# A change to a kernel

A Trainium2 kernel in raw Bass. Each change is traced through the code before it is run; then its result is given, and at the end why.

## The inputs

The reference program's inputs, by name, type and shape:

~~~text
x: float32 [50000, 64]
src: int32 [25000]
dst: int32 [25000]
edge_attr_64: float32 [25000, 64]
edge_type_4: int32 [25000]
L0_gnn_W_msg_w: float32 [64, 128]
L0_gnn_W_msg_b: float32 [64]
L0_gnn_W_apply_w: float32 [64, 128]
L0_gnn_W_apply_b: float32 [64]
L1_gnn_W: float32 [4, 64, 64]
L1_gnn_b: float32 [4, 64]
L1_gnn_w_ih: float32 [192, 64]
L1_gnn_w_hh: float32 [192, 64]
L1_gnn_b_ih: float32 [192]
L1_gnn_b_hh: float32 [192]
~~~

## The kernel

This version passes the check below. Parts that the changes do not touch are left out, as marked.

~~~python
import concourse.bass as bass
from concourse import mybir
from contextlib import ExitStack
F32 = mybir.dt.float32
I32 = mybir.dt.int32
BF16 = mybir.dt.bfloat16
U8 = mybir.dt.uint8
ALU = mybir.AluOpType
ACT = mybir.ActivationFunctionType
AX = mybir.AxisListType
P = 128
N = 50000
E = 25000
D = 64
NT = 4
STEPS = 5
EPS = 1e-5
ET = -(-E // P)
Q = 4
NQ = ET // Q
R = 7
NR = NQ // R
BT = N // P
NB = P * BT
TAIL = N - NB
G = 6
NG = BT // G
H = 2 * Q
HL = BT - H * (NQ - 1)
CH = 2 * R
X_RING = 5
ROWS = NB + P * ET
SKIP = 1000000
TAIL_P = E % P
def flat(ap):
    return ap.rearrange("p a b -> p (a b)")
def pipeline(eng, n, lags, back=2, tail=0):
    deep = max(lag for lag, _ in lags)
    for s in range(deep + back):
        for lag, body in lags:
            if s >= lag:
                body(s - lag)
    with eng.Fori(deep + back, n - tail) as s:
        for lag, body in lags:
            body(s - lag)
    for s in range(n - tail, n + deep):
        for lag, body in lags:
            if s - lag < n:
                body(s - lag)
class Steps:
    def __init__(self, sem, per):
        self.sem, self.per = sem, per
    def begin(self, eng, it):
        self.eng, self.it, self.done = eng, it, 0
    def mark(self, ins):
        self.done += 1
        assert self.done <= self.per
        ins.then_inc(self.sem, 1)
    def link(self, ins):
        self.mark(ins)
        self.eng.wait_ge(self.sem, self.per * self.it + self.done)
    def end(self):
        assert self.done == self.per, (self.done, self.per)
    def wait(self, eng, it, k=None):
        if isinstance(it, int) and it < 0:
            return
        eng.wait_ge(self.sem, self.per * it + (self.per if k is None else k))
def program(nc, x, edge_attr, dst_col, dst_next, dst_row, prev_last, src_col, slot_node, type_col,
            wm_t, bm, wa_t, ba, wl_t, bl, wih_t, whh_t, bih, bhh, out):
    ctx = ExitStack()
    with ctx:
        def sb(name, shape, dt=F32):
            return ctx.enter_context(nc.sbuf_tensor(name, shape, dt))
        def sem(name):
            return ctx.enter_context(nc.semaphore(name))
        node_row = nc.dram_tensor("node_row", [N, 1], I32, kind="Internal").ap()
        h0_tab = nc.dram_tensor("h0_tab", [N, D], F32, kind="Internal").ap()
        x1_tab = nc.dram_tensor("x1_tab", [ROWS, D], F32, kind="Internal").ap()
        state = [nc.dram_tensor(f"state{k}", [ROWS, D], F32, kind="Internal").ap() for k in range(STEPS)]
        def node_part(tab):
            return tab[0:NB, :].rearrange("(p t) d -> p (t d)", t=BT)
        def slot_part(tab):
            return tab[NB:ROWS, :].rearrange("(p t) d -> p (t d)", t=ET)
# ... lines 84 to 146 left out
        def carve(at, width):
            return shared[:, at * D:(at + width) * D]
        def tiles(ap, n):
            return ap.rearrange("p (n d) -> p n d", n=n)
# ... lines 151 to 157 left out
        ps = ctx.enter_context(nc.psum_tensor("ps", [P, 8, 512], F32))
# ... lines 159 to 201 left out
        def hold(eng):
            eng.sem_inc(s_held, 1)
        def gates_a():
            return ps[:, 4:6, :].rearrange("p a (t c) -> p (a t) c", c=4 * D)
        def gates_b():
            return ps[:, 6:8, :].rearrange("p a (t c) -> p (a t) c", c=4 * D)
# ... lines 208 to 210 left out
        def _(sp):
            def load(dst, src):
                consts.append(1)
                sp.dma_start(dst, src).then_inc(s_const, 16)
# ... lines 215 to 247 left out
            W = G * D
            x_v, h0_v = node_part(x), node_part(h0_tab)
            def b0_load(i):
                b0_vc.wait(sp, i - X_RING, 1)
                sp.dma_start(nring[:, bass.ds((i % X_RING) * W, W)], x_v[:, bass.ds(i * W, W)]).then_inc(b0_ld, 16)
            def b0_store_h0(i):
                b0_vb.wait(sp, i)
                sp.dma_start(h0_v[:, bass.ds(i * W, W)], flat(stage[:, :, :])).then_inc(b0_sth, 16)
            def b0_store_x1(i):
                b0_vc.wait(sp, i, 1)
                sp.dma_start(node_part(x1_tab)[:, bass.ds(i * W, W)], flat(x1b[:, :, :])).then_inc(b0_stx, 16)
            def b0_store_state(i):
                b0_vd.wait(sp, i)
                sp.dma_start(node_part(state[0])[:, bass.ds(i * W, W)], flat(hnew[:, 0:G, :])).then_inc(b0_sts, 16)
            def b0_arrived(s, n):
                if not isinstance(n, int) or n > 0:
                    sp.wait_ge(s, 16 * n)
                    hold(sp)
            pipeline(sp, NG, [(0, lambda i: b0_arrived(b0_ld, i)), (0, b0_load),
                              (2, lambda i: b0_arrived(b0_sth, i)), (2, b0_store_h0),
                              (4, lambda i: b0_arrived(b0_stx, i)), (4, b0_store_x1),
                              (5, lambda i: b0_arrived(b0_sts, i)), (5, b0_store_state)], back=7)
            C = CH * P
            def rows_in(r):
                if not isinstance(r, int) or r > 1:
                    sp.wait_ge(s_same, 2 * r - 2)
                sp.dma_start(drow[:, bass.ds((r % 2) * C, C)], dst_row[:, bass.ds(r * C, C)].to_broadcast([P, C])
                             ).then_inc(s_drow, 16)
                sp.wait_ge(s_drow, 16 * (r + 1))
                hold(sp)
# ... lines 278 to 281 left out
            V = Q * D
            def a0_load(i):
                b0_arrived(a0_ea, i)
                a0_he.wait(sp, i - 4)
                sp.dma_start(nring[:, bass.ds((i % 4) * V, V)], edge_attr[:, bass.ds(i * V, V)]).then_inc(a0_ea, 16)
            def a0_store_x1(i):
                a0_upd.wait(sp, i, 5)
                sp.dma_start(slot_part(x1_tab)[:, bass.ds(i * V, V)], flat(x1b[:, 0:Q, :])).then_inc(a0_stx, 16)
                sp.wait_ge(a0_stx, 16 * (i + 1))
                hold(sp)
            def a0_store(i):
                a0_vd.wait(sp, i)
                sp.dma_start(slot_part(state[0])[:, bass.ds(i * V, V)], h_slot[:, bass.ds(i * V, V)]).then_inc(a0_sts, 16)
                sp.wait_ge(a0_sts, 16 * (i + 1))
                hold(sp)
            sp.wait_ge(b0_sth, 16 * NG)
            b0_vd.wait(sp, NG - 1)
            pipeline(sp, NQ, [(0, a0_load), (4, a0_store_x1), (5, a0_store)], back=5)
            for k in range(STEPS):
                last = k == STEPS - 1
# ... lines 302 to 307 left out
                def cols(i):
                    w = (HL if isinstance(i, int) and i == NQ - 1 else H) * D
                    return bass.ds(i * H * D, w), w
# ... lines 311 to 323 left out
                def b_store(i):
                    it = i + k * NQ
                    if last:
                        sp.wait_ge(b_fin, i + 1)
                    else:
                        b_new.wait(sp, it)
                    c, w = cols(i)
                    sp.dma_start(dst_t[:, c], flat((fin if last else hnew)[:, :, :])[:, 0:w]).then_inc(b_st, 16)
                    sp.wait_ge(b_st, 16 * (it + 1))
                    hold(sp)
                def a_store(i):
                    it = i + k * NQ
                    a_new.wait(sp, it)
                    sp.dma_start(slot_part(state[k + 1])[:, bass.ds(i * V, V)],
                                 h_slot[:, bass.ds(i * V, V)]).then_inc(a_st, 16)
                    sp.wait_ge(a_st, 16 * (it + 1))
                    hold(sp)
                pipeline(sp, NQ, [(0, b_load), (2, b_store)] + ([] if last else [(4, a_store)]), back=6, tail=1)
            def f_load(i):
                if not isinstance(i, int):
                    sp.wait_ge(f_v, i - 3)
                sp.dma_start(nring[:, bass.ds((i % 4) * V, V)], slot_part(x1_tab)[:, bass.ds(i * V, V)]).then_inc(f_ld, 16)
                sp.wait_ge(f_ld, 16 * (i + 1))
                hold(sp)
# ... lines 348 to 354 left out
        def _(pool):
            setup = [0]
            def mark(ins):
                setup[0] += 1
                ins.then_inc(s_setup, 1)
                pool.wait_ge(s_setup, setup[0])
# ... lines 361 to 385 left out
            T = R * Q
            pool.wait_ge(s_prep, 9)
            pool.wait_ge(s_minit, 32)
            def step(ins):
                ins.then_inc(s_pool, 1)
# ... lines 391 to 419 left out
            def a0_quad_in(r, q):
                i = r * R + q
                for j in range(Q):
                    t = q * Q + j
                    pool.indirect_dma_start(out=xring[:, t * D:(t + 1) * D], out_offset=None, in_=x[:, :],
                                            in_offset=bass.IndirectOffsetOnAxis(ap=idx_st[:, 0, t:t + 1], axis=0)
                                            ).then_inc(a0_g[q], 16)
                    pool.indirect_dma_start(out=ring[:, t * D:(t + 1) * D], out_offset=None, in_=h0_tab[:, :],
                                            in_offset=bass.IndirectOffsetOnAxis(ap=idx_st[:, 1, t:t + 1], axis=0)
                                            ).then_inc(a0_g[q], 16)
            def forward(sems, q, r, per, quad_sem):
                pool.wait_ge(sems[q], per * (r + 1))
                pool.sem_inc(quad_sem, 1)
# ... lines 433 to 460 left out
                        it = r * R + q + k * NQ
                        a_stg.wait(pool, it - R)
                        hold(pool)
                        for j in range(Q):
                            t = q * Q + j
                            pool.indirect_dma_start(out=ring[:, t * D:(t + 1) * D], out_offset=None, in_=state[k][:, :],
                                                    in_offset=bass.IndirectOffsetOnAxis(ap=idx_st[:, 0, t:t + 1], axis=0)
                                                    ).then_inc(a_g[q], 16)
                        if q:
                            forward(a_g, q - 1, r + k * NR, 16 * Q, a_quad)
                    forward(a_g, R - 1, r + k * NR, 16 * Q, a_quad)
                a_round(0)
                with pool.Fori(1, NR) as r:
                    a_round(r)
                done += NR
            pool.wait_ge(b_st, 16 * NQ * STEPS)
            def f_round(r):
                step(pool.tensor_copy(idx_st[:, 0, :], own_idx[:, bass.ds(r * T, T)]))
                pool.wait_ge(s_pool, done + r + 1)
                for q in range(R):
                    pool.wait_ge(f_v, r * R + q + 1)
                    hold(pool)
                    for j in range(Q):
                        t = q * Q + j
                        pool.indirect_dma_start(out=out[:, :],
                                                out_offset=bass.IndirectOffsetOnAxis(ap=idx_st[:, 0, t:t + 1], axis=0),
                                                in_=ring[:, t * D:(t + 1) * D], in_offset=None,
                                                bounds_check=N - 1, oob_is_err=False).then_inc(f_sc[q], 16)
            f_round(0)
            with pool.Fori(1, NR) as r:
                for q in range(R):
                    pool.wait_ge(f_sc[q], 16 * Q * r)
                f_round(r)
            for q in range(R):
                pool.wait_ge(f_sc[q], 16 * Q * NR)
        @block.scalar
        def _(act):
            def copy(out_, in_):
                return nc.scalar.activation(out_, in_, ACT.Copy)
            def root(u, n, p=P):
                return nc.scalar.activation(ln_s[0:p, u, 3, 0:n], ln_s[0:p, u, 2, 0:n], ACT.Sqrt,
                                            bias=eps[0:p, :], scale=1.0 / D)
            act.wait_ge(s_setup, 24)
            act.wait_ge(s_prep, 5)
            root(0, 1, TAIL).then_inc(s_tailc, 1)
            def square(u, n):
                return nc.scalar.activation(ln_q[:, u, 0:n, :], ln_c[:, u, 0:n, :], ACT.Square)
            def one(steps, it, ins):
                steps.begin(act, it)
                steps.mark(ins())
                steps.end()
            def b0_root1(i):
                b0_vd.wait(act, i, 1)
                one(b0_rt1, i, lambda: root(1, G))
            def b0_root0(i):
                b0_vb.wait(act, i, 1)
                one(b0_rt0, i, lambda: root(0, G))
            def b0_copy(i):
                b0_tr.wait(act, i)
                b0_mm.wait(act, i - 1)
                b0_ev.begin(act, i)
                b0_ev.mark(copy(hT[0:D, 0:3 * P], ps[0:D, 0, 0:3 * P]))
                b0_ev.mark(copy(hT[0:D, 3 * P:6 * P], ps[0:D, 1, 0:3 * P]))
                b0_ev.end()
            def b0_square1(i):
                b0_vc.wait(act, i)
                b0_vd.wait(act, i - 1, 1)
                one(b0_sq1, i, lambda: square(1, G))
            def b0_square0(i):
                b0_va.wait(act, i)
                b0_vb.wait(act, i - 1, 1)
                one(b0_sq0, i, lambda: square(0, G))
            pipeline(act, NG, [(4, b0_root1), (1, b0_root0), (2, b0_copy), (3, b0_square1), (0, b0_square0)])
            b0_vd.wait(act, NG - 1)
            act.wait_ge(b0_stx, 16 * NG)
            V = Q * D
            def a0_he_in(i):
                a0_he.begin(act, i)
                act.wait_ge(a0_quad, i + 1)
                a0_p0.wait(act, i - 1)
                a0_he.mark(copy(he[:, :, 0:D], tiles(ring[:, bass.ds((i % R) * V, V)], Q)))
                act.wait_ge(a0_ea, 16 * (i + 1))
                a0_he.mark(copy(he[:, :, D:2 * D], tiles(nring[:, bass.ds((i % 4) * V, V)], Q)))
                a0_he.end()
            def a0_copy(i):
                a0_p0.wait(act, i)
                a0_p1.wait(act, i - 1)
                one(a0_ev, i, lambda: copy(heT, ps[:, 0, :]))
            def a0_hi(i):
                a0_msg.wait(act, i, 1)
                a0_p2.wait(act, i - 1, 1)
                a0_cut.begin(act, i)
                a0_cut.mark(copy(parts[:, 0, :, 0:D], m[:, :, :]))
            def a0_mid(i):
                a0_msg.wait(act, i, 2)
                a0_cut.mark(copy(parts[:, 1, :, 0:D], mres[:, :, :]))
                a0_cut.end()
            def a0_root0(i):
                a0_vb.wait(act, i, 1)
                one(a0_rt0, i, lambda: root(0, Q))
            def a0_copy_h(i):
                a0_p2.wait(act, i)
                a0_p3.wait(act, i - 1)
                one(a0_evh, i, lambda: copy(hT[0:D, 0:Q * P], ps[0:D, 1, :]))
            def a0_root1(i):
                a0_vd.wait(act, i, 1)
                one(a0_rt1, i, lambda: root(1, Q))
            def a0_square0(i):
                a0_va.wait(act, i)
                a0_vb.wait(act, i - 1, 1)
                one(a0_sq0, i, lambda: square(0, Q))
            def a0_square1(i):
                a0_upd.wait(act, i)
                a0_vd.wait(act, i - 1, 1)
                one(a0_sq1, i, lambda: square(1, Q))
            pipeline(act, NQ, [(4, a0_root1), (1, a0_root0), (1, a0_hi), (1, a0_mid), (2, a0_copy_h),
                               (0, a0_he_in), (3, a0_square1), (0, a0_copy), (0, a0_square0)])
            a0_vd.wait(act, NQ - 1)
            for k in range(STEPS):
                at = lambda i: i + k * NQ
                def stage_nodes(i):
                    act.wait_ge(b_ld, 16 * (at(i) + 1))
                    b_tr.wait(act, at(i) - 1)
                    one(b_stg, at(i), lambda: copy(flat(stage_b), nring[:, bass.ds((at(i) % 4) * H * D, H * D)]))
                def copy_nodes(u):
                    def body(i):
                        b_tr.wait(act, at(i), u + 1)
                        b_gate.wait(act, at(i) - 1, u + 1)
                        if u == 0:
                            b_ev.begin(act, at(i))
                        b_ev.mark(copy(hT_b[0:D, u * Q * P:(u + 1) * Q * P], ps[0:D, 0, :]))
                    return body
                def sigmoid_nodes(u):
                    def body(i):
                        b_gate.wait(act, at(i), u + 1)
                        if u == 0:
                            b_sig.begin(act, at(i))
                            b_new.wait(act, at(i) - 1)
                        b_sig.mark(nc.scalar.activation(rz_b[:, u * Q:(u + 1) * Q, :], gates_b()[:, :, 0:2 * D], ACT.Sigmoid))
                    return body
                def tanh_nodes(i):
                    b_pre.wait(act, at(i))
                    b_new.wait(act, at(i) - 1)
                    one(b_tanh, at(i), lambda: nc.scalar.activation(flat(cn_b), flat(pre_b), ACT.Tanh))
                def stage_src(i):
                    act.wait_ge(a_quad, at(i) + 1)
                    a_tr.wait(act, at(i) - 1)
                    one(a_stg, at(i), lambda: copy(flat(stage[:, 0:Q, :]), ring[:, bass.ds((i % R) * V, V)]))
                def copy_src(i):
                    a_tr.wait(act, at(i))
                    a_mm.wait(act, at(i) - 1)
                    one(a_ev, at(i), lambda: copy(hT[0:D, 0:Q * P], ps[0:D, 0, :]))
                def type0(i):
                    a_mm.wait(act, at(i))
                    a_res.wait(act, at(i) - 1)
                    one(a_m0, at(i), lambda: copy(m[:, :, :], psf[:, 512:1536].rearrange("p (a t d) -> p a t d", t=NT, d=D)[:, :, 0, :]))
                def hi(i):
                    a_msg.wait(act, at(i))
                    a_agg.wait(act, at(i) - 1)
                    a_cut.begin(act, at(i))
                    a_cut.mark(copy(parts[:, 0, :, 0:D], m[:, :, :]))
                def mid(i):
                    a_res.wait(act, at(i), 1)
                    a_cut.mark(copy(parts[:, 1, :, 0:D], mres[:, :, :]))
                    a_cut.end()
                def stage_slots(i):
                    a_trh.wait(act, at(i) - 1)
                    one(a_stgh, at(i), lambda: copy(flat(stage2[:, :, :]), h_slot[:, bass.ds(i * V, V)]))
                def copy_slots(i):
                    a_trh.wait(act, at(i))
                    a_gate.wait(act, at(i) - 1)
                    one(a_evh, at(i), lambda: copy(stack[D:2 * D, :], ps[0:D, 0, :]))
                def sigmoid_slots(i):
                    a_gate.wait(act, at(i))
                    a_new.wait(act, at(i) - 1)
                    one(a_sig, at(i), lambda: nc.scalar.activation(rz[:, :, :], gates_a()[:, :, 0:2 * D], ACT.Sigmoid))
                def tanh_slots(i):
                    a_pre.wait(act, at(i))
                    one(a_tanh, at(i), lambda: nc.scalar.activation(flat(cn[:, :, :]), flat(pre[:, :, :]), ACT.Tanh))
                pipeline(act, NQ, [(2, hi), (2, tanh_nodes), (2, mid), (2, stage_slots), (3, sigmoid_slots),
                                   (2, copy_slots), (3, tanh_slots), (0, stage_nodes), (1, sigmoid_nodes(0)),
                                   (0, copy_nodes(0)), (0, stage_src), (1, type0), (0, copy_src),
                                   (1, sigmoid_nodes(1)), (0, copy_nodes(1))])
        @block.vector
        def _(dve):
            count = [0]
            def link(ins):
                count[0] += 1
                ins.then_inc(s_prep, 1)
                dve.wait_ge(s_prep, count[0])
            def ln_head(st, u, src, n, p=P):
                wide = lambda a: a.rearrange("p (n o) -> p n o", o=1).to_broadcast([p, n, D])
                st(nc.vector.tensor_reduce(ln_s[0:p, u, 0, 0:n], src, axis=AX.X, op=ALU.add))
                st(nc.vector.tensor_scalar(ln_s[0:p, u, 1, 0:n], ln_s[0:p, u, 0, 0:n], -1.0 / D, None, ALU.mult))
                st(nc.vector.tensor_tensor(ln_c[0:p, u, 0:n, :], src, wide(ln_s[0:p, u, 1, 0:n]), ALU.add))
                st(nc.vector.tensor_tensor(ln_q[0:p, u, 0:n, :], ln_c[0:p, u, 0:n, :], ln_c[0:p, u, 0:n, :], ALU.mult))
            def ln_sum(u, n, p=P):
                return nc.vector.tensor_reduce(ln_s[0:p, u, 2, 0:n], ln_q[0:p, u, 0:n, :], axis=AX.X, op=ALU.add)
            def ln_inv(u, n, p=P):
                return nc.vector.reciprocal(ln_s[0:p, u, 4, 0:n], ln_s[0:p, u, 3, 0:n])
            def ln_out(u, dst, n, p=P):
                wide = ln_s[0:p, u, 4, 0:n].rearrange("p (n o) -> p n o", o=1).to_broadcast([p, n, D])
                return nc.vector.scalar_tensor_tensor(dst, ln_c[0:p, u, 0:n, :], 0.0, wide, ALU.max, ALU.mult)
            dve.wait_ge(s_tail, 16)
            ln_head(link, 0, x1b[0:TAIL, 0:1, :], 1, TAIL)
            link(ln_sum(0, 1, TAIL))
            dve.wait_ge(s_tailc, 1)
            link(ln_inv(0, 1, TAIL))
            link(ln_out(0, hnew[0:TAIL, 0:1, :], 1, TAIL))
            dve.wait_ge(s_const, 16 * len(consts))
            link(nc.vector.tensor_tensor(last_f[:, :], dst_i[:, :], dstn_i[:, :], ALU.is_equal))
            link(nc.vector.scalar_tensor_tensor(own_idx[:, :], last_f[:, :], float(SKIP), dst_i[:, :], ALU.mult, ALU.add))
            link(nc.vector.tensor_copy(dst_f[:, :], dst_i[:, :]))
            link(nc.vector.tensor_copy(prev_f[:, :], prev_i[:, :]))
            for t in range(3):
                link(nc.vector.tensor_scalar(tmask[:, t, :], type_i[:, :], float(t + 1), None, ALU.is_equal))
            dve.wait_ge(s_setup, 24)
            link(nc.vector.tensor_tensor(wh[D:D + 1, :], brow_i[D:D + 1, 0:3 * D], brow_h[D:D + 1, 0:3 * D], ALU.add))
            link(nc.vector.tensor_tensor(b3acc[:, 0, :], b3f[:, 0, :], b3f[:, 1, :], ALU.add))
            link(nc.vector.tensor_copy(b3part[:, 0, :], b3acc[:, 0, :]))
            link(nc.vector.tensor_tensor(b3acc[:, 1, :], b3acc[:, 0, :], b3part[:, 0, :], ALU.subtract))
            link(nc.vector.tensor_copy(b3part[:, 1, :], b3acc[:, 1, :]))
            link(nc.vector.tensor_tensor(b3acc[:, 0, :], b3acc[:, 1, :], b3part[:, 1, :], ALU.subtract))
            link(nc.vector.tensor_scalar(b3acc[:, 1, :], b3part[:, 0, :], ident[0:3, 0:1], None, ALU.mult))
            link(nc.vector.scalar_tensor_tensor(b3acc[:, 1, :], b3part[:, 1, :], ident[0:3, 1:2], b3acc[:, 1, :], ALU.mult, ALU.add))
            link(nc.vector.scalar_tensor_tensor(bias3[0:3, :], b3acc[:, 0, :], ident[0:3, 2:3], b3acc[:, 1, :], ALU.mult, ALU.add))
            dve.wait_ge(s_tail, 32)
            W = G * D
            def ln_centre(st, u, src, n):
                wide = ln_s[:, u, 1, 0:n].rearrange("p (n o) -> p n o", o=1).to_broadcast([P, n, D])
                st.link(nc.vector.tensor_reduce(ln_s[:, u, 0, 0:n], src, axis=AX.X, op=ALU.add))
                st.link(nc.vector.tensor_scalar(ln_s[:, u, 1, 0:n], ln_s[:, u, 0, 0:n], -1.0 / D, None, ALU.mult))
                st.mark(nc.vector.tensor_tensor(ln_c[:, u, 0:n, :], src, wide, ALU.add))
            def xs(i):
                return tiles(nring[:, bass.ds((i % X_RING) * W, W)], G)
            def stored(s, i):
                if not isinstance(i, int) or i > 0:
                    dve.wait_ge(s, 16 * i)
            def b0_sum1(i):
                b0_vd.begin(dve, i)
                b0_sq1.wait(dve, i)
                b0_vd.mark(ln_sum(1, G))
            def b0_sum0(i):
                b0_vb.begin(dve, i)
                b0_sq0.wait(dve, i)
                b0_vb.mark(ln_sum(0, G))
            def b0_x1(i):
                b0_vc.begin(dve, i)
                b0_mm.wait(dve, i)
                stored(b0_stx, i)
                b0_vc.link(nc.vector.scalar_tensor_tensor(x1b, tiles(ps[:, 2, 0:W], G), 0.0, xs(i), ALU.max, ALU.add))
            def b0_out1(i):
                b0_rt1.wait(dve, i)
                b0_vd.link(ln_inv(1, G))
                stored(b0_sts, i)
                b0_vd.mark(ln_out(1, hnew[:, 0:G, :], G))
                b0_vd.end()
            def b0_out0(i):
                b0_rt0.wait(dve, i)
                b0_vb.link(ln_inv(0, G))
                b0_tr.wait(dve, i - 1)
                stored(b0_sth, i)
                b0_vb.mark(ln_out(0, stage[:, :, :], G))
                b0_vb.end()
            def b0_centre1(i):
                b0_vd.wait(dve, i - 1)
                b0_sq1.wait(dve, i - 1)
                ln_centre(b0_vc, 1, x1b, G)
                b0_vc.end()
            def b0_centre0(i):
                b0_va.begin(dve, i)
                dve.wait_ge(b0_ld, 16 * (i + 1))
                b0_vb.wait(dve, i - 1)
                ln_centre(b0_va, 0, xs(i), G)
                b0_va.end()
            pipeline(dve, NG, [(4, b0_sum1), (1, b0_sum0), (3, b0_x1), (4, b0_out1), (1, b0_out0),
                               (3, b0_centre1), (0, b0_centre0)])
            with dve.Fori(0, ET // CH) as r:
                dve.wait_ge(s_drow, 16 * (r + 1))
                rows = drow[:, bass.ds((r % 2) * CH * P, CH * P)].rearrange("p (t e) -> p t e", e=P)
                def wide(v, p):
                    return v[:, bass.ds(r * CH, CH)].rearrange("p (t o) -> p t o", o=1).to_broadcast([p, CH, P])
                def tile_block(v):
                    return v[:, bass.ds(r * CH * P, CH * P)].rearrange("p (t e) -> p t e", e=P)
                nc.vector.tensor_tensor(tile_block(same), rows, wide(dst_f, P), ALU.is_equal).then_inc(s_same, 1)
                nc.vector.tensor_tensor(tile_block(cont), rows[0:D + 1], wide(prev_f, D + 1), ALU.is_equal).then_inc(s_same, 1)
            dve.wait_ge(s_same, 2 * ET // CH)
            V = Q * D
            dve.wait_ge(b0_stx, 16 * NG)
            dve.wait_ge(b0_sts, 16 * NG)
            link(nc.vector.memset(aggT, 0.0))
            link(nc.vector.memset(stack[:, :], 0.0))
            def xq(i):
                return tiles(xring[:, bass.ds((i % R) * V, V)], Q)
            def a0_sum1(i):
                a0_vd.begin(dve, i)
                a0_sq1.wait(dve, i)
                a0_vd.mark(ln_sum(1, Q))
            def a0_sum0(i):
                a0_vb.begin(dve, i)
                a0_sq0.wait(dve, i)
                a0_vb.mark(ln_sum(0, Q))
            def a0_m(i):
                a0_msg.begin(dve, i)
                a0_p1.wait(dve, i)
                a0_cut.wait(dve, i - 1)
                bias = bm_all[:, :].rearrange("p (o d) -> p o d", o=1).to_broadcast([P, Q, D])
                a0_msg.link(nc.vector.tensor_tensor(m[:, :, :], tiles(ps[:, 2, 0:V], Q), bias, ALU.add))
            def a0_out1(i):
                a0_rt1.wait(dve, i)
                a0_vd.link(ln_inv(1, Q))
                a0_vd.mark(ln_out(1, tiles(h_slot[:, bass.ds(i * V, V)], Q), Q))
                a0_vd.end()
            def a0_rest(i):
                a0_cut.wait(dve, i, 1)
                a0_msg.link(nc.vector.tensor_tensor(mres[:, :, :], m[:, :, :], parts[:, 0, :, 0:D], ALU.subtract))
            def a0_out0(i):
                a0_rt0.wait(dve, i)
                a0_vb.link(ln_inv(0, Q))
                a0_p2.wait(dve, i - 1)
                a0_vb.mark(ln_out(0, stage[:, 0:Q, :], Q))
                a0_vb.end()
            def a0_low(i):
                a0_cut.wait(dve, i, 2)
                a0_msg.mark(nc.vector.tensor_tensor(parts[:, 2, :, 0:D], mres[:, :, :], parts[:, 1, :, 0:D], ALU.subtract))
                a0_msg.end()
            def a0_update(i):
                a0_upd.begin(dve, i)
                a0_p3.wait(dve, i)
                agg = ps[:, 5, 0:Q * (D + 1)].rearrange("p (a b) -> p a b", b=D + 1)
                a0_upd.link(nc.vector.tensor_scalar(rdeg[:, 0, :], agg[:, :, D], 1.0, None, ALU.max))
                a0_upd.link(nc.vector.reciprocal(rdeg[:, 1, :], rdeg[:, 0, :]))
                wide = rdeg[:, 1, :].rearrange("p (n o) -> p n o", o=1).to_broadcast([P, Q, D])
                a0_upd.link(nc.vector.tensor_tensor(fin[:, 0:Q, :], agg[:, :, 0:D], wide, ALU.mult))
                a0_upd.link(nc.vector.tensor_tensor(fin[:, 0:Q, :], tiles(ps[:, 6, 0:V], Q), fin[:, 0:Q, :], ALU.add))
                stored(a0_stx, i)
                a0_upd.link(nc.vector.scalar_tensor_tensor(x1b[:, 0:Q, :], fin[:, 0:Q, :], 0.0, xq(i), ALU.max, ALU.add))
                a0_vd.wait(dve, i - 1)
                ln_centre(a0_upd, 1, x1b[:, 0:Q, :], Q)
                a0_upd.end()
            def a0_sums(i):
                a0_sum.begin(dve, i)
                a0_p2.wait(dve, i, 1)
                a0_p3.wait(dve, i - 1)
                for j in range(Q):
                    before = (j + Q - 1) % Q * P + P - 1
                    c = slice(j * P, (j + 1) * P)
                    a0_sum.link(nc.vector.scalar_tensor_tensor(
                        aggT[0:D + 1, c], cont[:, bass.ds((i * Q + j) * P, P)], aggT[0:D + 1, before:before + 1],
                        ps[0:D + 1, 4, c], ALU.mult, ALU.add))
                a0_sum.end()
            def a0_centre0(i):
                a0_va.begin(dve, i)
                dve.wait_ge(a0_quad, i + 1)
                a0_vb.wait(dve, i - 1)
                ln_centre(a0_va, 0, xq(i), Q)
                a0_va.end()
            pipeline(dve, NQ, [(1, a0_m), (4, a0_sum1), (1, a0_sum0), (1, a0_rest), (4, a0_out1), (1, a0_low),
                               (1, a0_out0), (3, a0_update), (2, a0_sums), (0, a0_centre0)])
            dve.wait_ge(s_tailnow, 16)
            link(nc.vector.tensor_tensor(tail_f[:, 0:1], tail_now[:, :], slot_row[:, ET - 1:ET], ALU.is_equal))
            link(nc.vector.tensor_scalar(tail_f[:, 1:2], cand[:, :], -float(SKIP), None, ALU.add))
            link(nc.vector.tensor_tensor(tail_f[:, 2:3], tail_f[:, 0:1], tail_f[:, 1:2], ALU.mult))
            link(nc.vector.tensor_scalar(tail_f[:, 3:4], tail_f[:, 2:3], float(SKIP), None, ALU.add))
            link(nc.vector.tensor_tensor(own_idx[:, ET - 1:ET], own_idx[:, ET - 1:ET], tail_f[:, 3:4], ALU.min))
            link(nc.vector.memset(hT_b[D:2 * D, :], 0.0))
            nc.vector.memset(hT_b[D:D + 1, :], 1.0).then_inc(s_ones, 1)
            for k in range(STEPS):
                last = k == STEPS - 1
                at = lambda i: i + k * NQ
                if k:
                    a_gate.wait(dve, k * NQ - 1)
                link(nc.vector.memset(stack[0:D, Q * P - 1:Q * P], 0.0))
                def rest(i):
                    a_res.begin(dve, at(i))
                    a_cut.wait(dve, at(i), 1)
                    a_res.link(nc.vector.tensor_tensor(mres[:, :, :], m[:, :, :], parts[:, 0, :, 0:D], ALU.subtract))
                def low(i):
                    a_cut.wait(dve, at(i), 2)
                    a_res.mark(nc.vector.tensor_tensor(parts[:, 2, :, 0:D], mres[:, :, :], parts[:, 1, :, 0:D], ALU.subtract))
                    a_res.end()
                def blend_nodes(i):
                    b_new.begin(dve, at(i))
                    h = tiles(nring[:, bass.ds((at(i) % 4) * H * D, H * D)], H)
                    b_tanh.wait(dve, at(i))
                    b_new.mark(nc.vector.tensor_tensor(blend_b[:, :, :], h, cn_b, ALU.subtract))
                def blend_nodes2(i):
                    b_new.wait(dve, at(i), 1)
                    b_new.link(nc.vector.tensor_tensor(blend_b[:, :, :], blend_b[:, :, :], rz_b[:, :, D:2 * D], ALU.mult))
                    stored(b_st, at(i))
                    b_new.mark(nc.vector.tensor_tensor(hnew[:, :, :], blend_b[:, :, :], cn_b, ALU.add))
                    b_new.end()
                    if last:
                        b_new.wait(dve, at(i))
                        dve.wait_ge(b_ld1, 16 * (i + 1))
                        x1 = tiles(xring_b[:, bass.ds((at(i) % 4) * H * D, H * D)], H)
                        nc.vector.tensor_tensor(fin[:, :, :], hnew[:, :, :], x1, ALU.add).then_inc(b_fin, 1)
                def pre_slots(i):
                    a_pre.begin(dve, at(i))
                    a_sig.wait(dve, at(i))
                    a_pre.link(nc.vector.tensor_tensor(pre[:, :, :], gates_a()[:, :, 2 * D:3 * D], rz[:, :, 0:D], ALU.mult))
                    a_pre.mark(nc.vector.tensor_tensor(pre[:, :, :], gates_a()[:, :, 3 * D:4 * D], pre[:, :, :], ALU.add))
                    a_pre.end()
                def run_sums(i):
                    a_sum.begin(dve, at(i))
                    a_agg.wait(dve, at(i))
                    a_gate.wait(dve, at(i) - 1)
                    for j in range(Q):
                        before = (j + Q - 1) % Q * P + P - 1
                        c = slice(j * P, (j + 1) * P)
                        a_sum.link(nc.vector.scalar_tensor_tensor(
                            stack[0:D, c], cont[0:D, bass.ds((i * Q + j) * P, P)], stack[0:D, before:before + 1],
                            ps[0:D, 3, c], ALU.mult, ALU.add))
                    a_sum.end()
                def blend_slots(i):
                    a_new.begin(dve, at(i))
                    h = tiles(h_slot[:, bass.ds(i * V, V)], Q)
                    a_tanh.wait(dve, at(i))
                    a_new.link(nc.vector.tensor_tensor(blend[:, :, :], h, cn[:, :, :], ALU.subtract))
                    a_new.link(nc.vector.tensor_tensor(blend[:, :, :], blend[:, :, :], rz[:, :, D:2 * D], ALU.mult))
                    a_new.mark(nc.vector.tensor_tensor(h, blend[:, :, :], cn[:, :, :], ALU.add))
                    a_new.end()
                def pre_nodes(u):
                    def body(i):
                        if u == 0:
                            b_pre.begin(dve, at(i))
                        half = slice(u * Q, (u + 1) * Q)
                        b_sig.wait(dve, at(i), u + 1)
                        b_tanh.wait(dve, at(i) - 1)
                        b_pre.link(nc.vector.tensor_tensor(pre_b[:, half, :], gates_b()[:, :, 2 * D:3 * D],
                                                           rz_b[:, half, 0:D], ALU.mult))
                        b_pre.mark(nc.vector.tensor_tensor(pre_b[:, half, :], pre_b[:, half, :],
                                                           bin_all[:, :].rearrange("p (o d) -> p o d", o=1).to_broadcast([P, Q, D]), ALU.add))
                    return body
                def by_type(i):
                    a_msg.begin(dve, at(i))
                    a_msg.link(nc.vector.tensor_copy(tm_st[:, :, :], tmask[:, :, bass.ds(i * Q, Q)]))
                    a_m0.wait(dve, at(i))
                    all_t = psf[:, 512:1536].rearrange("p (a t d) -> p a t d", t=NT, d=D)
                    for t in range(1, NT):
                        hold(dve)
                        mask = tm_st[:, t - 1, :].rearrange("p (n o) -> p n o", o=1).to_broadcast([P, Q, D])
                        a_msg.link(nc.vector.copy_predicated(m[:, :, :], mask, all_t[:, :, t, :]))
                    a_msg.end()
                pipeline(dve, NQ, [(2, rest), (2, blend_nodes), (2, low), (2, blend_nodes2), (3, pre_slots), (2, run_sums),
                                   (3, blend_slots), (1, pre_nodes(0)), (1, by_type), (1, pre_nodes(1))])
            def f_add(i, ring_free):
                dve.wait_ge(f_ld, 16 * (i + 1))
                slot = (i % R) * V
                nc.vector.tensor_tensor(ring[:, bass.ds(slot, V)], h_slot[:, bass.ds(i * V, V)],
                                        nring[:, bass.ds((i % 4) * V, V)], ALU.add).then_inc(f_v, 1)
            a_new.wait(dve, NQ * STEPS - 1)
            a_stg.wait(dve, NQ * STEPS - 1)
            for q in range(R):
                f_add(q, None)
            with dve.Fori(1, NR) as r:
                for q in range(R):
                    dve.wait_ge(f_sc[q], 16 * Q * r)
                    f_add(r * R + q, None)
        @block.tensor
        def _(pe):
            pe.wait_ge(s_setup, 24)
            pe.wait_ge(s_const, 16 * len(consts))
            pe.wait_ge(s_prep, 23)
            def transposes(src, n, bank):
                hold(pe)
                for j in range(n):
                    b, c = (bank + j // 3, j % 3) if n == G else (bank, j)
                    last = nc.tensor.transpose(ps[0:D, b, c * P:(c + 1) * P], src[:, j, :], ident[:, :])
                return last
            def b0_transpose(i):
                b0_vb.wait(pe, i)
                b0_ev.wait(pe, i - 1)
                b0_tr.begin(pe, i)
                b0_tr.mark(transposes(stage, G, 0))
            def b0_own(i):
                b0_ev.wait(pe, i)
                b0_vc.wait(pe, i - 1, 1)
                for j in range(G):
                    last = nc.tensor.matmul(ps[:, 2, j * D:(j + 1) * D], hT[:, j * P:(j + 1) * P], wa1[:, :], start=True, stop=True)
                b0_mm.begin(pe, i)
                b0_mm.mark(last)
            pipeline(pe, NG, [(3, b0_own), (2, b0_transpose)])
            def a0_0(i):
                a0_p0.begin(pe, i)
                a0_he.wait(pe, i)
                a0_ev.wait(pe, i - 1)
                for j in range(Q):
                    last = nc.tensor.transpose(ps[:, 0, j * P:(j + 1) * P], he[:, j, :], ident[:, :])
                a0_p0.mark(last)
            def a0_1(i):
                a0_p1.begin(pe, i)
                a0_ev.wait(pe, i)
                a0_msg.wait(pe, i - 1, 1)
                for j in range(Q):
                    last = nc.tensor.matmul(ps[:, 2, j * D:(j + 1) * D], heT[:, j * P:(j + 1) * P], wm[:, :], start=True, stop=True)
                a0_p1.mark(last)
            def sums(i, wide, bank):
                for j in range(Q):
                    for part in range(3):
                        last = nc.tensor.matmul(ps[0:wide, bank, j * P:(j + 1) * P], parts[:, part, j, 0:wide],
                                                same[:, bass.ds((i * Q + j) * P, P)], start=part == 0, stop=part == 2)
                return last
            def a0_2(i):
                a0_p2.begin(pe, i)
                a0_msg.wait(pe, i)
                a0_sum.wait(pe, i - 1)
                a0_p2.mark(sums(i, D + 1, 4))
                a0_vb.wait(pe, i)
                a0_evh.wait(pe, i - 1)
                a0_p2.mark(transposes(stage, Q, 1))
            def a0_3(i):
                a0_p3.begin(pe, i)
                a0_sum.wait(pe, i)
                a0_evh.wait(pe, i)
                a0_upd.wait(pe, i - 1, 4)
                for j in range(Q):
                    nc.tensor.matmul(ps[:, 5, j * (D + 1):(j + 1) * (D + 1)], aggT[:, j * P:(j + 1) * P], wa2[:, :], start=True, stop=True)
                for j in range(Q):
                    last = nc.tensor.matmul(ps[:, 6, j * D:(j + 1) * D], hT[:, j * P:(j + 1) * P], wa1[:, :], start=True, stop=True)
                a0_p3.mark(last)
            pe.wait_ge(s_same, 2 * ET // CH)
            pipeline(pe, NQ, [(3, a0_3), (2, a0_2), (1, a0_1), (0, a0_0)])
            a0_vd.wait(pe, NQ - 1)
            pe.wait_ge(s_ones, 1)
            for k in range(STEPS):
                at = lambda i: i + k * NQ
                def one(steps, it, last):
                    steps.begin(pe, it)
                    steps.mark(last)
                def transpose_slots(i):
                    a_stgh.wait(pe, at(i))
                    if isinstance(i, int) and i == NQ - 1:
                        a_evh.wait(pe, at(i) - 1)
                    else:
                        b_ev.wait(pe, at(i) + 1)
                    one(a_trh, at(i), transposes(stage2, Q, 0))
                def transpose_nodes(u):
                    def body(i):
                        if u == 0:
                            b_stg.wait(pe, at(i))
                            a_evh.wait(pe, at(i) - 2)
                            if isinstance(i, int) and i == 1:
                                b_ev.wait(pe, at(0))
                            b_tr.begin(pe, at(i))
                        else:
                            a_ev.wait(pe, at(i))
                        b_tr.mark(transposes(stage_b[:, u * Q:(u + 1) * Q, :], Q, 0))
                    return body
                def transpose_src(i):
                    a_stg.wait(pe, at(i))
                    b_ev.wait(pe, at(i), 1)
                    one(a_tr, at(i), transposes(stage, Q, 0))
                def messages(i):
                    a_ev.wait(pe, at(i))
                    a_msg.wait(pe, at(i) - 1)
                    for j in range(Q):
                        last = nc.tensor.matmul(psf[:, 512 + j * 256:768 + j * 256], hT[:, j * P:(j + 1) * P], wl[:, :],
                                                start=True, stop=True)
                    one(a_mm, at(i), last)
                def tile_sums(i):
                    a_res.wait(pe, at(i))
                    a_sum.wait(pe, at(i) - 1)
                    one(a_agg, at(i), sums(i, D, 3))
                def gates_slots(i):
                    a_sum.wait(pe, at(i))
                    a_evh.wait(pe, at(i))
                    a_pre.wait(pe, at(i) - 1)
                    for j in range(Q):
                        o = gates_a()[:, j, :]
                        nc.tensor.matmul(o, stack[:, j * P:(j + 1) * P], wg[:, :], start=True, stop=False)
                        last = nc.tensor.matmul(o, ones3[:, :], bias3[:, :], start=False, stop=True)
                    one(a_gate, at(i), last)
                def gates_nodes(u):
                    def body(i):
                        b_ev.wait(pe, at(i), u + 1)
                        if u == 0:
                            b_pre.wait(pe, at(i) - 1)
                            b_gate.begin(pe, at(i))
                        else:
                            b_pre.wait(pe, at(i), 1)
                        for j in range(Q):
                            last = nc.tensor.matmul(gates_b()[:, j, 0:3 * D], hT_b[:, (u * Q + j) * P:(u * Q + j + 1) * P],
                                                    wh[:, :], start=True, stop=True)
                        b_gate.mark(last)
                    return body
                pipeline(pe, NQ, [(3, gates_slots), (2, transpose_slots), (2, tile_sums), (1, gates_nodes(0)),
                                  (0, transpose_nodes(0)), (1, messages), (0, transpose_src),
                                  (1, gates_nodes(1)), (0, transpose_nodes(1))], back=3)
def kernel(x, src, dst, edge_attr_64, edge_type_4, L0_gnn_W_msg_w, L0_gnn_W_msg_b, L0_gnn_W_apply_w,
           L0_gnn_W_apply_b, L1_gnn_W, L1_gnn_b, L1_gnn_w_ih, L1_gnn_w_hh, L1_gnn_b_ih, L1_gnn_b_hh):
    import numpy as np
    import concourse.bacc as bacc
    from concourse.bass_utils import run_bass_kernel_spmd
    slots = P * ET
    pads = slots - E
    def columns(v, pad):
        v = np.concatenate([np.asarray(v), np.asarray(pad, np.int32)])
        return np.ascontiguousarray(v.reshape(ET, P).T)
    dst, src, kind = np.asarray(dst), np.asarray(src), np.asarray(edge_type_4)
    none = np.full(pads, -1, np.int32)
    tail = np.concatenate([np.arange(NB, N, dtype=np.int32), np.zeros(pads - TAIL, np.int32)])
    ea = np.concatenate([np.asarray(edge_attr_64), np.zeros((pads, D), np.float32)])
    arrays = {
        "x": np.asarray(x),
        "edge_attr": np.ascontiguousarray(ea.reshape(ET, P, D).transpose(1, 0, 2).reshape(P, ET * D)),
        "dst_col": columns(dst, none),
        "dst_next": columns(dst[1:], np.full(pads + 1, -1, np.int32)),
        "dst_row": np.concatenate([dst, np.full(pads, -2, np.int32)]).reshape(1, slots),
        "prev_last": np.concatenate([np.full(1, -3, np.int32), dst[P - 1::P][:ET - 1]]).reshape(1, ET),
        "src_col": columns(src, np.zeros(pads, np.int32)),
        "slot_node": columns(dst, tail),
        "type_col": columns(kind, np.zeros(pads, np.int32)),
        "wm_t": np.ascontiguousarray(np.asarray(L0_gnn_W_msg_w).T),
        "bm": np.asarray(L0_gnn_W_msg_b),
        "wa_t": np.ascontiguousarray(np.asarray(L0_gnn_W_apply_w).T),
        "ba": np.asarray(L0_gnn_W_apply_b),
        "wl_t": np.ascontiguousarray(np.asarray(L1_gnn_W).transpose(2, 0, 1).reshape(D, NT * D)),
        "bl": np.asarray(L1_gnn_b),
        "wih_t": np.ascontiguousarray(np.asarray(L1_gnn_w_ih).T),
        "whh_t": np.ascontiguousarray(np.asarray(L1_gnn_w_hh).T),
        "bih": np.asarray(L1_gnn_b_ih),
        "bhh": np.asarray(L1_gnn_b_hh),
    }
    nc = bacc.Bacc("TRN2", target_bir_lowering=False, num_devices=1)
    args = [nc.dram_tensor(f"in_{name}", a.shape, mybir.dt.from_np(a.dtype), kind="ExternalInput").ap()
            for name, a in arrays.items()]
    out = nc.dram_tensor("out", [N, D], F32, kind="ExternalOutput").ap()
    program(nc, *args, out)
    r = run_bass_kernel_spmd(nc, [{f"in_{name}": a for name, a in arrays.items()}], core_ids=[0])
    return r.results[0]["out"]
~~~

## The check

Each version is built for the chip and then run in the instruction-level simulator with its race detector on. The run must end, and the outputs must be finite and agree with the reference within bounds. A version can fail by a data race, a semaphore race, a deadlock, NaN or inf, wrong values, a read of memory that it has not written, or a refusal by the build. The simulator fills memory that was never written with NaN and refuses most reads of bytes that still belong to an earlier tile.

## Change 1, to the kernel above

~~~diff
--- before.py
+++ after.py
@@ -573,8 +573,8 @@
                 a0_upd.wait(act, i)
                 a0_vd.wait(act, i - 1, 1)
                 one(a0_sq1, i, lambda: square(1, Q))
-            pipeline(act, NQ, [(4, a0_root1), (1, a0_root0), (1, a0_hi), (1, a0_mid), (2, a0_copy_h),
-                               (0, a0_he_in), (3, a0_square1), (0, a0_copy), (0, a0_square0)])
+            pipeline(act, NQ, [(0, a0_he_in), (1, a0_hi), (4, a0_root1), (1, a0_root0), (1, a0_mid), (0, a0_square0),
+                               (0, a0_copy), (2, a0_copy_h), (3, a0_square1)])
             a0_vd.wait(act, NQ - 1)
             for k in range(STEPS):
                 at = lambda i: i + k * NQ
@@ -816,7 +816,7 @@
                 ln_centre(a0_va, 0, xq(i), Q)
                 a0_va.end()
             pipeline(dve, NQ, [(1, a0_m), (4, a0_sum1), (1, a0_sum0), (1, a0_rest), (4, a0_out1), (1, a0_low),
-                               (1, a0_out0), (3, a0_update), (2, a0_sums), (0, a0_centre0)])
+                               (1, a0_out0), (0, a0_centre0), (3, a0_update), (2, a0_sums)])
             dve.wait_ge(s_tailnow, 16)
             link(nc.vector.tensor_tensor(tail_f[:, 0:1], tail_now[:, :], slot_row[:, ET - 1:ET], ALU.is_equal))
             link(nc.vector.tensor_scalar(tail_f[:, 1:2], cand[:, :], -float(SKIP), None, ALU.add))
@@ -980,7 +980,7 @@
                     last = nc.tensor.matmul(ps[:, 6, j * D:(j + 1) * D], hT[:, j * P:(j + 1) * P], wa1[:, :], start=True, stop=True)
                 a0_p3.mark(last)
             pe.wait_ge(s_same, 2 * ET // CH)
-            pipeline(pe, NQ, [(3, a0_3), (2, a0_2), (1, a0_1), (0, a0_0)])
+            pipeline(pe, NQ, [(1, a0_1), (3, a0_3), (0, a0_0), (2, a0_2)])
             a0_vd.wait(pe, NQ - 1)
             pe.wait_ge(s_ones, 1)
             for k in range(STEPS):
~~~

### Trace

1. Hunks.
 - ACT: the nine a0 bodies are reordered with lags kept. It touches a0_he, a0_cut, a0_rt0/1, a0_sq0/1, a0_ev, a0_evh; he, heT, hT, parts, ln_s, ln_q; reads of PSUM banks 0 and 1.
 - DVE: `(0, a0_centre0)` moves ahead of a0_update and a0_sums. It touches a0_va, ln_s and ln_c half 0, xring.
 - PE: order becomes a0_1, a0_3, a0_0, a0_2. It touches banks 0, 1, 2, 4, 5, 6.

2. Is there a cycle inside a middle step s=20? PE runs p1(19), p3(17), p0(20), p2(18). p1(19) needs a0_ev(19), from ACT step 19, and a0_msg(18,1), from DVE step 19. p3(17) needs a0_sum(17), a0_evh(17) and a0_upd(16,4), all step 19. p0(20) needs a0_he(20) from ACT step 20. p2(18) needs a0_msg(18), a0_sum(17), a0_vb(18), a0_evh(17), all step 19. Only p0 reaches into the current step.

3. The dangerous pair is hi on ACT: `a0_p2.wait(act, i - 1, 1)` with i=19 wants p2(18), which now sits behind p0(20) on PE, and that wants a0_he(20). Does ACT issue he_in(20) before hi(19)? Yes: the new list starts `(0, a0_he_in), (1, a0_hi)`. he_in(20) itself needs a0_p0(19), a0_quad and a0_ea, so the ring of waits stays open.

4. Remaining ACT and DVE waits at s=20. DVE m(19) needs p1(19). sum1(16) and sum0(19) need sq1(16), sq0(19) from ACT step 19. rest(19) needs hi(19); out1(16) needs root1(16), which needs sum1(16); low(19) needs mid(19), behind root0(19), which needs sum0(19). out0(19) needs root0(19) and p2(18). centre0(20) follows. ACT square0(20) needs it; only he_in through mid precede square0, and all are satisfiable. copy(20) needs p0(20) and p1(19). copy_h(18) needs p2(18) and p3(17). update(17) needs p3(17), sums(18) needs p2(18), and square1(17) needs update(17). A complete order exists.

5. Trips at the ends. Step 0: ACT he_in(0), square0(0), copy(0); DVE centre0(0); PE p0(0). Step 1: p1(0), p0(1); hi(0) waits only for m(0), since p2(-1) is skipped. At s=NQ, he_in, p0 and centre0 drop out, and hi(NQ-1) needs p2(NQ-2), still issued there. At s=NQ+3 root1, sum1 and out1 finish. Loops unroll at least lag+2 trips, so symbolic indices stay positive.

6. Can the earlier he_in starve on feeders? SP load(20) needs a0_he(16), and earlier SP stores need upd(15,5) and vd(14), all from step 18. update(17)'s `stored(a0_stx, i)` needs store_x1(16), which follows load(20) on SP and waits on upd(16,5). a0_round is partly left out; the printed forward shows only that quad counts follow gather completion. Any xring slot reuse over seven slots looks back to update(i-7), well behind step i. Nothing printed links a gather to the current step.

7. Does early centre0 overwrite ln_c half 0 under a reader? out0 is marked just before it, but `b0`'s counterpart aside, the line here is `a0_vb.wait(dve, i - 1)`, full count: it waits for out0(i-1), whose own chain includes square0(i-1). The Trainium skill's VectorE page warns that same-engine reads after writes need a semaphore; the reduce and scale are linked, so that holds. update uses half 1, and its centre waits a0_vd(i-1).

8. PSUM and staging under the new PE order. Bank 0: p0 waits a0_ev(i-1). Bank 1: p2 waits a0_evh(i-1). Bank 2: p1 waits a0_msg(i-1,1). Bank 4: p2 waits a0_sum(i-1). Banks 5 and 6: p3 waits upd(i-1,4), past both reads. The skill's PSUM page wants semaphore guards by bank; each is present.
 SBUF: he waits p0(i-1), heT p1(i-1), hT p3(i-1), stage p2(i-1), parts p2(i-1,1), aggT p3(i-1), m cut(i-1). None depended on list position.

9. Steps counters: hi begins and mid ends a0_cut for one i, with no other a0_cut body between; m/rest/low, sum0/out0 and sum1/out1 keep their order. Each of these semaphores keeps a single incrementing engine, so no wait gains a second source.

10. Phase edges: ACT still waits b0_vd(NG-1) and b0_stx before he_in(0); SP's a0 loads follow b0_sth, and out0(0) still sits behind he_in(0) through square0(0), so stage stays protected. The closing a0_vd(NQ-1) waits are unchanged.

11. Forecast: a pass. The riskiest change is p0 ahead of p2 with hi waiting on p2; he_in placed before hi closes it. The remaining doubt is the omitted a0_round.

Verdict before the run: it passes the check (chance of passing: 92 in 100).

### Result

The version passed the check.

## Why change 1 passed

A near version deadlocked:

~~~text
DeadlockException: Deadlock detected!
simulate(): machine quiescent with 6 timeline(s) still parked — deadlock:
  Core 0: DVE waits for ACT, ACT waits for DVE.
  The program has branches, so an instruction said to be still to come may never run.
  Core 0: DVE is stuck at I-6399 (TensorTensor, kernel.py:776): a0_cut (Sem141) is 0 and must be >= 1. ACT I-4138 (Activation, kernel.py:499) would add 1, but comes 2 instructions after I-4135, where ACT is stuck; 13 more instructions would add to it.
[cut]
~~~

From that version to this one:

~~~diff
--- before.py
+++ after.py
@@ -574,5 +574,5 @@
                 a0_vd.wait(act, i - 1, 1)
                 one(a0_sq1, i, lambda: square(1, Q))
-            pipeline(act, NQ, [(0, a0_he_in), (0, a0_square0), (1, a0_hi), (4, a0_root1), (1, a0_root0), (1, a0_mid),
+            pipeline(act, NQ, [(0, a0_he_in), (1, a0_hi), (4, a0_root1), (1, a0_root0), (1, a0_mid), (0, a0_square0),
                                (0, a0_copy), (2, a0_copy_h), (3, a0_square1)])
             a0_vd.wait(act, NQ - 1)
@@ -816,6 +816,6 @@
                 ln_centre(a0_va, 0, xq(i), Q)
                 a0_va.end()
-            pipeline(dve, NQ, [(1, a0_m), (4, a0_sum1), (1, a0_sum0), (1, a0_rest), (0, a0_centre0), (4, a0_out1), (1, a0_low),
-                               (1, a0_out0), (3, a0_update), (2, a0_sums)])
+            pipeline(dve, NQ, [(1, a0_m), (4, a0_sum1), (1, a0_sum0), (1, a0_rest), (4, a0_out1), (1, a0_low),
+                               (1, a0_out0), (0, a0_centre0), (3, a0_update), (2, a0_sums)])
             dve.wait_ge(s_tailnow, 16)
             link(nc.vector.tensor_tensor(tail_f[:, 0:1], tail_now[:, :], slot_row[:, ET - 1:ET], ALU.is_equal))
~~~

The easiest place to break was the loop between ACT and DVE around `a0_square0` and `a0_centre0`. The rule comes from the code: each engine issues its list in order, so a body stuck on a wait holds back every body after it.

In the near version, ACT in step 1 runs `a0_he_in(1)`, then `a0_square0(1)`, then `a0_hi(0)`. The square opens with `a0_va.wait(act, i)`, so it needs `a0_centre0(1)`. On DVE that body stood behind `a0_rest(0)`, which opens with `a0_cut.wait(dve, i, 1)` and is served only by `a0_hi(0)`. Each engine waits for the other.

The message fits: DVE is stuck with `a0_cut` at 0, needing 1, and ACT's I-4138 would add 1 but stands behind I-4135. The message does not name I-4135's wait; it is likely the `a0_va` wait of `a0_square0(1)`.

The passing list `(0, a0_he_in), (1, a0_hi), (4, a0_root1), (1, a0_root0), (1, a0_mid), (0, a0_square0)` issues the square after everything that DVE needs to reach `a0_centre0`, among them `a0_hi` for `a0_rest`, `a0_root1` for `a0_out1`, `a0_mid` for `a0_low`, `a0_root0` for `a0_out0`. Moving the square behind `a0_hi` opens that loop, but by reading it would not have been enough. In the near DVE list `a0_centre0(1)` also stood ahead of `a0_out0(0)`, and its `a0_vb.wait(dve, i - 1)` needs the last mark of `a0_out0(0)`, so DVE would have blocked itself there. The second hunk, which puts `a0_centre0` behind `a0_out0`, removes that fault; neither move was run alone.

On a chip. No chip run of this version is shown, and a pass in the simulator leaves that open.

The trace in hindsight. The forecast was right. Step 4 decided it: it walks DVE through rest, out1, low and out0 to centre0, and notes that only `a0_he_in` through `a0_mid` precede the square on ACT. Step 7 notes that `a0_centre0` waits for the full `a0_vb` count of `a0_out0(i-1)`, the order that the second hunk restores. One slip is in step 6: `a0_he(16)` comes from ACT step 16, not step 18, which is earlier and changes nothing. Step 11 names another place as riskiest, p0 ahead of p2 with hi waiting on p2; step 3 closes that loop properly, but the near run shows the square against `a0_hi` as the order that broke. Step 6 rests partly on the left-out a0_round, for the reuse of xring slots; the pass settles that doubt for the simulator.

To carry over. When bodies of software-pipelined engine lists are reordered, check for each body moved forward that no body it now precedes on its engine is needed, directly or through another engine's list order, to satisfy its own wait.
